# A change to a kernel

A Trainium2 kernel in raw Bass. Each change is traced through the code before it is run; then its result is given, and at the end why.

## The inputs

From the reference program:

~~~python
kernel_name = 'mk_flamingo_gated_d2_seqx_r8_9fe5d6'
~~~

The reference program's inputs, by name, type and shape:

~~~text
x: float32 [16, 64, 256]
ctx_512: float32 [16, 64, 64]
g_xattn: float32 [2]
g_ffn: float32 [2]
L0_xattn_Wq: float32 [2048, 256]
L0_xattn_w_kc_q: float32 [16, 128, 192]
L0_xattn_w_kc_kv: float32 [16, 128, 64]
L0_xattn_W_qr: float32 [16, 192, 64]
L0_xattn_W_kr: float32 [16, 64, 64]
L0_xattn_Wo: float32 [256, 2048]
L0_ffn_router_gate: float32 [8, 256]
L0_ffn_expert_gate_up: float32 [8, 256, 256]
L0_ffn_expert_down: float32 [8, 128, 256]
L1_xattn_Wq: float32 [2048, 256]
L1_xattn_w_kc_q: float32 [16, 128, 192]
L1_xattn_w_kc_kv: float32 [16, 128, 64]
L1_xattn_W_qr: float32 [16, 192, 64]
L1_xattn_W_kr: float32 [16, 64, 64]
L1_xattn_Wo: float32 [256, 2048]
L1_ffn_Wr: float32 [16, 256]
L1_ffn_bias: float32 [16]
L1_ffn_Wg: float32 [16, 256, 128]
L1_ffn_Wu: float32 [16, 256, 128]
L1_ffn_Wd: float32 [16, 128, 256]
L1_ffn_sWg: float32 [256, 128]
L1_ffn_sWu: float32 [256, 128]
L1_ffn_sWd: float32 [128, 256]
~~~

## The kernel

This version passes the check below. Parts that the changes do not touch are left out, as marked.

~~~python
from contextlib import ExitStack
import numpy as np
import concourse.bass as bass
from concourse import mybir
P = 128
NB, S, DM = 16, 64, 256
L, DC = 64, 64
H, K, DQ, R = 16, 128, 192, 64
HP = H // 2
TOK = NB * S
NT = TOK // P
NCH = DM // P
HALF = 512
E0, E1 = 8, 16
INTER = 128
EPS_LN, EPS_TOPK = 1e-5, 1e-9
RSQRT_GUESS = 0x5F3759DF
NEWTON_OPS = 12
BIG = 4.0
F32 = mybir.dt.float32
F32R = mybir.dt.float32r
I32 = mybir.dt.int32
ALU = mybir.AluOpType
ACT = mybir.ActivationFunctionType
AX = mybir.AxisListType.X
QH = DQ // 2
GU = 4 * INTER
PACKF = GU + DM
# ... lines 29 to 32 left out
def build(nc, x, kvT, kvTrot, kv, cosT, sinT, cosR, sinR, cosQ, sinQ, attn0, attn1, ffn0, ffn1,
          router0, router1, bias1, gates, ident_d, iota_d, out):
    with ExitStack() as ctx:
        def sb(name, shape, dt=F32):
            return ctx.enter_context(nc.sbuf_tensor(name, shape, dt))
        def split(name, shape):
            return [sb(f"{name}_{part}", shape, F32R) for part in ("hi", "lo")]
        def sem(name):
            return ctx.enter_context(nc.semaphore(name))
        X = sb("X", [P, NT, DM])
        xn = sb("xn", [P, NT, DM])
        xnT = sb("xnT", [P, NCH, TOK])
        xs = split("xs", [P, NCH, TOK])
        ident = sb("ident", [P, P])
        kbd = sb("kbd", [P, NB, 2 * L])
        vbd = sb("vbd", [P, NB, 2 * DC])
        W = [sb(f"W{u}", [P, max(PACK0, PACK1)]) for u in range(2)]
        WF = [sb(f"WF{u}", [P, PACKF]) for u in range(2)]
        stats = sb("stats", [P, NT, 6])
        meanvar = sb("meanvar", [P, NT, 2])
        rstd, varep, newton = sb("rstd", [P, NT]), sb("varep", [P, NT]), sb("newton", [P, NT])
        gate = sb("gate", [P, 4])
        tgate = sb("tgate", [P, 4])
        wr = [sb("wr0", [P, NCH, E0]), sb("wr1", [P, NCH, E1])]
        bias_s = sb("bias_s", [P, E1])
        iota = sb("iota", [P, E1])
        coef = sb("coef", [P, NT, E1 + 1])
        rt = [sb(f"rt{n}", [P, NT, E1]) for n in range(4)]
        rs = [sb(f"rs{n}", [P, NT]) for n in range(5)]
        cosT_s, sinT_s = sb("cosT_s", [P, L]), sb("sinT_s", [P, L])
        cosR_s, sinR_s = sb("cosR_s", [P, DC]), sb("sinR_s", [P, DC])
        cosQ_s, sinQ_s = sb("cosQ_s", [P, 3, S]), sb("sinQ_s", [P, 3, S])
        A = split("A", [P, NCH, 2 * DQ])
        qc = sb("qc", [P, 2, TOK])
        qs = sb("qs", [P, 2, TOK])
        qb = sb("qb", [P, 2, TOK])
        G = sb("G", [P, TOK])
        probs = sb("probs", [P, NT, 2, L])
        rowmax = sb("rowmax", [P, NT, 2])
        rowsum = sb("rowsum", [P, NT, 2])
        rowrec = sb("rowrec", [P, NT, 2])
        PT = sb("PT", [P, HP, TOK])
        N_sb = sb("N_sb", [P, HP, DM])
        Wp = sb("Wp", [P, 3, 2 * DC])
        T1 = sb("T1", [P, 2 * DC])
        M = split("M", [P, NCH, 2 * DC])
        kvT_s, kvTrot_s, kv_s = qc[:, 0, :], qc[:, 1, :], qs[:, 0, :]
        ropeA, ropeB = qb[:, 0, :], qb[:, 1, :]
        WG = [split(f"WG{u}", [P, GU]) for u in range(2)]
        WD = [split(f"WD{u}", [P, DM]) for u in range(2)]
        silu = sb("silu", [P, 2, HALF])
        hid = sb("hid", [P, 2, HALF])
        hT = [split(f"hT{u}", [P, TOK]) for u in range(2)]
        psum = [ctx.enter_context(nc.psum_tensor(f"ps{n}", [P, HALF], F32)) for n in range(8)]
        x_loaded = [sem(f"x_loaded{k}") for k in range(2)]
        const_loaded, kv_loaded, ident_loaded = sem("const_loaded"), sem("kv_loaded"), sem("ident_loaded")
        gate_ready, zeros_ready = sem("gate_ready"), sem("zeros_ready")
        kv_step, kv_ready = sem("kv_step"), sem("kv_ready")
# ... lines 91 to 101 left out
        class AttnSems:
            def __init__(s, n):
# ... lines 104 to 106 left out
                s.wp, s.wp_ev = sem(p + "wp"), sem(p + "wp_ev")
                s.t1, s.t1_ev = sem(p + "t1"), sem(p + "t1_ev")
                s.m, s.m_hi, s.m_ev = sem(p + "m"), sem(p + "m_hi"), sem(p + "m_ev")
                s.n, s.n_ev = sem(p + "n"), sem(p + "n_ev")
                s.q, s.q_ev = sem(p + "q"), sem(p + "q_ev")
                s.g, s.g_ev = sem(p + "g"), sem(p + "g_ev")
                s.s = sem(p + "s")
                s.max, s.sub = sem(p + "max"), sem(p + "sub")
                s.exp, s.sum = sem(p + "exp"), sem(p + "sum")
                s.rec, s.p = sem(p + "rec"), sem(p + "p")
                s.t, s.t_ev = sem(p + "t"), sem(p + "t_ev")
                s.c, s.c_ev = sem(p + "c"), sem(p + "c_ev")
                s.o, s.x = sem(p + "o"), sem(p + "x")
        class FfnSems:
            def __init__(s, n):
# ... lines 122 to 124 left out
                s.dhi, s.wd = sem(p + "dhi"), sem(p + "wd")
                s.logits, s.route, s.rexp = sem(p + "logits"), sem(p + "route"), sem(p + "rexp")
                s.gu = sem(p + "gu")
                s.silu, s.hid = sem(p + "silu"), sem(p + "hid")
                s.hhi, s.h = sem(p + "hhi"), sem(p + "h")
                s.d, s.x = sem(p + "d"), sem(p + "x")
        ln = [LnSems(n) for n in range(4)]
        at = [AttnSems(n) for n in range(2)]
        ff = [FfnSems(n) for n in range(2)]
        EXPERTS = [E0, E1 + 1]
        @block.sync
        def _(sp):
            def row(a, n):
                return a[bass.ds(n, 1)].rearrange("a p c -> (a p) c")
            xv = x.rearrange("(t p) d -> p t d", p=P)
            for k in range(2):
                sp.dma_start(X[:, 4 * k:4 * k + 4, :], xv[:, 4 * k:4 * k + 4, :]).then_inc(x_loaded[k], 16)
            sp.dma_start(ident[:], ident_d).then_inc(ident_loaded, 16)
            sp.dma_start(W[0][:, 0:PACK0], attn0[0]).then_inc(at[0].w[0], 16)
            for dst, src in ((kvT_s, kvT), (kvTrot_s, kvTrot), (kv_s, kv), (cosT_s[:], cosT),
                             (sinT_s[:], sinT), (cosR_s[:], cosR), (sinR_s[:], sinR)):
                sp.dma_start(dst, src).then_inc(kv_loaded, 16)
            for dst, src in ((cosQ_s[:], cosQ), (sinQ_s[:], sinQ), (gate[:], gates), (bias_s[:], bias1),
                             (iota[:], iota_d), (wr[0][:], router0), (wr[1][:], router1)):
                sp.dma_start(dst, src).then_inc(const_loaded, 16)
            sp.dma_start(W[1][:, 0:PACK0], attn0[1]).then_inc(at[0].w[1], 16)
            for u in range(2):
                sp.dma_start(WF[u][:], ffn0[u]).then_inc(ff[0].w[u], 16)
            with sp.Fori(0, HP // 2 - 1) as j:
                for u in range(2):
# ... lines 155 to 170 left out
            with sp.Fori(0, (EXPERTS[1] - 3) // 2) as j:
                for u in range(2):
                    sp.wait_ge(ff[1].wd, 2 * j + u + 1)
                    sp.dma_start(WF[u][:], row(ffn1, 2 * j + 2 + u)).then_inc(ff[1].w[u], 16)
            sp.wait_ge(ff[1].wd, EXPERTS[1] - 2)
            sp.dma_start(WF[0][:], ffn1[EXPERTS[1] - 1]).then_inc(ff[1].w[0], 16)
            ov = out.rearrange("(t p) d -> p t d", p=P)
            for t in range(NT):
                sp.wait_ge(ff[1].x, NT * (EXPERTS[1] - 1) + t + 1)
                sp.dma_start(ov[:, t, :], X[:, t, :]).then_inc(out_written, 16)
            sp.wait_ge(out_written, 16 * NT)
        @block.gpsimd
        def _(pool):
            nc.gpsimd.memset(vbd[:], 0.0).then_inc(zeros_ready, 1)
            nc.gpsimd.memset(kbd[:], 0.0).then_inc(zeros_ready, 1)
            nc.gpsimd.memset(coef[:], 1.0).then_inc(zeros_ready, 1)
            def normalise(s):
                with pool.Fori(0, HP) as i:
                    for h in range(2):
                        pool.wait_ge(s.rec, 2 * i + h + 1)
                        part = probs[:, 4 * h:4 * h + 4]
                        nc.gpsimd.tensor_tensor(
                            part, part, rowrec[:, 4 * h:4 * h + 4, :].unsqueeze(3).to_broadcast([P, 4, 2, L]),
                            ALU.mult).then_inc(s.p, 1)
            def split_weights(n):
                s = ff[n]
                def gate_up(e, u):
                    pool.wait_ge(s.ghi, e + 1)
                    nc.gpsimd.tensor_tensor(WG[u][1][:], WF[u][:, 0:GU], WG[u][0][:].bitcast(F32),
                                            ALU.subtract).then_inc(s.wg, 1)
                def down(e, u):
                    pool.wait_ge(s.dhi, e + 1)
                    nc.gpsimd.tensor_tensor(WD[u][1][:], WF[u][:, GU:PACKF], WD[u][0][:].bitcast(F32),
                                            ALU.subtract).then_inc(s.wd, 1)
# ... lines 205 to 214 left out
                    gate_up(e, e % 2)
                    down(e - 1, (e - 1) % 2)
                down(EXPERTS[n] - 1, (EXPERTS[n] - 1) % 2)
            normalise(at[0])
            split_weights(0)
            normalise(at[1])
            split_weights(1)
        @block.tensor
        def _(pe):
            def product(dst, lhs, rhs, start=True, stop=True):
                nc.tensor.matmul(dst, lhs[0], rhs[0], start=start, stop=False)
                nc.tensor.matmul(dst, lhs[0], rhs[1], start=False, stop=False)
                return nc.tensor.matmul(dst, lhs[1], rhs[0], start=False, stop=stop)
            def cut(parts, *index):
                return [part[index] for part in parts]
            def transpose_tiles(n, g, banks):
                for b in range(2):
                    for k in range(2):
# ... lines 233 to 251 left out
            def scores(s, i):
                for h in range(2):
# ... lines 254 to 260 left out
                    last.then_inc(s.s, 1)
            def transposes(s, i, banks):
                for h in range(2):
                    pe.wait_ge(s.p, 2 * i + h + 1)
                    for t in range(4):
                        last = nc.tensor.transpose(psum[banks[h]][:, t * P:(t + 1) * P],
                                                   probs[:, 4 * h + t].rearrange("p a l -> p (a l)"), ident[:])
                    last.then_inc(s.t, 1)
            def context_and_output(s):
                pe.wait_ge(s.t_ev, 2 * HP)
                for b in range(NB):
                    if b >= 8:
                        pe.wait_ge(s.c_ev, b - 7)
                    nc.tensor.matmul(psum[b % 8][:, :], vbd[:, b, :], PT[:, :, b * S:(b + 1) * S],
                                     start=True, stop=True).then_inc(s.c, 1)
                pe.wait_ge(s.n_ev, HP)
                for t in range(NT):
                    pe.wait_ge(s.c_ev, max(2 * t + 2, t + 9))
                    for p in range(HP):
                        last = nc.tensor.matmul(psum[t][:, 0:DM], PT[:, p, t * P:(t + 1) * P], N_sb[:, p, :],
                                                start=(p == 0), stop=(p == HP - 1))
                    last.then_inc(s.o, 1)
            def attention0():
                s = at[0]
# ... lines 285 to 301 left out
                def body(i, u, count, first=False, final=False):
# ... lines 303 to 333 left out
                                                        start=(k == 0), stop=(k == 2))
                        last.then_inc(s.g, 1)
                    if first:
                        pe.wait_ge(kv_ready, 2)
                    else:
                        pe.wait_ge(s.t_ev, 2 * i)
                    scores(s, i)
                pe.wait_ge(s.w[0], 16)
# ... lines 342 to 344 left out
                    body(2 * j + 1, 1, j + 1)
                    body(2 * j + 2, 0, j + 2)
                body(HP - 1, 1, HP // 2, final=True)
                transposes(s, HP - 1, (6, 7))
                context_and_output(s)
            def attention1():
                s = at[1]
# ... lines 352 to 371 left out
                def body(i, u, count, first=False, final=False):
# ... lines 373 to 396 left out
                    if not final:
                        pe.wait_ge(s.t1_ev, i + 2)
                        m(W[1 - u])
                    if not first:
                        pe.wait_ge(s.t_ev, 2 * i)
                body(0, 0, 1, first=True)
                with pe.Fori(0, HP // 2 - 1) as j:
                    body(2 * j + 1, 1, j + 1)
                    body(2 * j + 2, 0, j + 2)
                body(HP - 1, 1, HP // 2, final=True)
                transposes(s, HP - 1, (0, 1))
                context_and_output(s)
            def first_score_weights():
                s = at[1]
# ... lines 411 to 445 left out
                def down(i, u, first=False):
                    pe.wait_ge(s.wd, i + 1)
                    for t in range(NT):
                        if t % 4 == 0:
                            pe.wait_ge(s.h, 2 * i + t // 4 + 1)
                        if t % 2 == 0 and not first:
                            pe.wait_ge(s.x, NT * (i - 1) + t + 2)
                        last = product(psum[4 + t // 2][:, (t % 2) * DM:(t % 2 + 1) * DM],
                                       cut(hT[u], slice(None), slice(t * P, (t + 1) * P)), cut(WD[u], slice(None)))
                        if t % 2:
                            last.then_inc(s.d, 1)
# ... lines 457 to 493 left out
        def _(act):
            def copy(dst, src):
                return nc.scalar.activation(dst, src, ACT.Copy)
            def transposed_tiles(n, g, banks):
                for b in range(2):
# ... lines 499 to 501 left out
                    if n % 2:
                        copy(xnT[:, :, tk], src)
                    copy(xs[0][:, :, tk], src).then_inc(ln[n].hi, 1)
            def exps(s, i, h):
                act.wait_ge(s.sub, 2 * i + h + 1)
                part = probs[:, 4 * h:4 * h + 4]
                nc.scalar.activation(part, part, ACT.Exp).then_inc(s.exp, 1)
            def queries(s, i):
                for h in range(2):
                    act.wait_ge(s.g, 2 * i + h + 1)
                    copy(G[:, h * HALF:(h + 1) * HALF], psum[4 + h][:]).then_inc(s.g_ev, 1)
            def transposed(s, i, banks):
                for h in range(2):
                    act.wait_ge(s.t, 2 * i + h + 1)
                    copy(PT[:, bass.ds(i, 1), h * HALF:(h + 1) * HALF].rearrange("p a t -> p (a t)"),
                         psum[banks[h]][:]).then_inc(s.t_ev, 1)
            def out_weights(s, i, bank):
                act.wait_ge(s.n, i + 1)
                copy(N_sb[:, bass.ds(i, 1), :].rearrange("p a t -> p (a t)"), psum[bank][:, 0:DM]).then_inc(s.n_ev, 1)
            def score_weights(s, i, bank, rows, sets):
                act.wait_ge(s.wp, i + 1)
                copy(Wp[0:rows, 0:sets, :],
                     psum[bank][0:rows, 0:sets * P].rearrange("p (c d) -> p c d", c=sets)).then_inc(s.wp_ev, 1)
            def context(s):
                for b in range(NB):
                    act.wait_ge(s.c, b + 1)
                    copy(PT[:, :, b * S:(b + 1) * S],
                         psum[b % 8][:].rearrange("p (h s) -> p h s", h=HP)).then_inc(s.c_ev, 1)
            def gate_up_upper(n, e, u, count):
                act.wait_ge(ff[n].w[u], 16 * count)
                copy(WG[u][0][:], WF[u][:, 0:GU]).then_inc(ff[n].ghi, 1)
            def down_upper(n, u):
                copy(WD[u][0][:], WF[u][:, GU:PACKF]).then_inc(ff[n].dhi, 1)
            def first_experts(n):
                for e in range(2):
                    gate_up_upper(n, e, e, 1)
                    down_upper(n, e)
            def attention0():
                s = at[0]
                def query_weights(i):
                    for c in range(NCH):
                        act.wait_ge(s.a, 2 * i + c + 1)
                        copy(A[0][:, c, :], psum[c][:, 0:2 * DQ]).then_inc(s.a_hi, 1)
                def body(i, first=False, final=False):
                    if not first:
                        exps(s, i - 1, 0)
                        exps(s, i - 1, 1)
                        transposed(s, i - 1, (6, 7))
                    if not final:
                        query_weights(i + 1)
                    score_weights(s, i, 3, P, 3)
                    out_weights(s, i, 2)
                    queries(s, i)
                query_weights(0)
                transposed_tiles(0, 1, (6, 7))
                body(0, first=True)
                with act.Fori(1, HP - 1) as i:
                    body(i)
                first_experts(0)
                body(HP - 1, final=True)
                exps(s, HP - 1, 0)
                exps(s, HP - 1, 1)
                transposed(s, HP - 1, (6, 7))
                context(s)
            def t1_and_m(i, which):
                s = at[1]
                if which == 0:
                    act.wait_ge(s.t1, i + 1)
                    copy(T1[:], psum[3][:, 0:2 * DC]).then_inc(s.t1_ev, 1)
                else:
                    act.wait_ge(s.m, i + 1)
                    copy(M[0][:], psum[3][:, 0:4 * DC].rearrange("p (c r) -> p c r", c=NCH)).then_inc(s.m_hi, 1)
            def attention1():
                s = at[1]
                def body(i, first=False, final=False):
                    if not final:
                        score_weights(s, i + 1, 2, QH, 2)
                    if not first:
                        exps(s, i - 1, 0)
                        exps(s, i - 1, 1)
                    else:
                        transposed_tiles(2, 1, (6, 7))
                    queries(s, i)
                    if not final:
                        t1_and_m(i + 1, 0)
                    out_weights(s, i, 2)
                    if not first:
                        transposed(s, i - 1, (0, 1))
                    if not final:
                        t1_and_m(i + 1, 1)
                body(0, first=True)
                with act.Fori(1, HP - 1) as i:
                    body(i)
                first_experts(1)
                body(HP - 1, final=True)
                exps(s, HP - 1, 0)
                exps(s, HP - 1, 1)
                transposed(s, HP - 1, (0, 1))
                context(s)
            def experts(n):
                s = ff[n]
                nr = (E0, E1)[n]
                def gates(i, h, first=False):
                    act.wait_ge(s.gu, 4 * i + 2 * h + 1)
                    if not first:
                        act.wait_ge(s.hid, 2 * i + h - 1)
                    nc.scalar.activation(silu[:, h, :], psum[2 * h][:], ACT.Silu).then_inc(s.silu, 1)
                def hidden_upper(i, u, h):
                    act.wait_ge(s.hid, 2 * i + h + 1)
                    copy(hT[u][0][:, h * HALF:(h + 1) * HALF], hid[:, h, :]).then_inc(s.hhi, 1)
                def body(i, u, count, first=False, gu=True, d=True):
                    gates(i, 0, first)
                    if first:
                        transposed_tiles(2 * n + 1, 1, (6, 7))
                    gates(i, 1, first)
                    if gu:
                        act.wait_ge(s.gu, 4 * i + 4)
                        gate_up_upper(n, i + 2, u, count)
                    hidden_upper(i, u, 0)
                    hidden_upper(i, u, 1)
                    if d and not first:
                        act.wait_ge(s.d, NT // 2 * i)
                        down_upper(n, 1 - u)
# ... lines 625 to 648 left out
        def _(dve):
            V = nc.vector
            def normalise(n, g, arrived, lower=None):
# ... lines 652 to 675 left out
                for t in tiles:
                    V.tensor_scalar(xn[:, t, :], X[:, t, :], meanvar[:, t, 0:1], rstd[:, t:t + 1],
                                    ALU.subtract, ALU.mult).then_inc(s.xn, 1)
            def lower_part(n, g, banks):
                for b in range(2):
                    dve.wait_ge(ln[n].hi, 2 * g + b + 1)
                    tk = slice((4 * g + 2 * b) * P, (4 * g + 2 * b + 2) * P)
                    V.tensor_tensor(xs[1][:, :, tk], psum[banks[b]][:].rearrange("p (c k) -> p c k", c=NCH),
                                    xs[0][:, :, tk].bitcast(F32), ALU.subtract).then_inc(ln[n].lo, 1)
            def layer_norm(n, arrived, banks):
                normalise(n, 0, arrived)
                normalise(n, 1, arrived, lower=lambda: lower_part(n, 0, banks))
            def rope_context():
                dve.wait_ge(kv_loaded, 16 * 7)
                nb, hd = NB, DC // 2
                def by_b(a):
                    return a.rearrange("p (b l) -> p b l", b=nb)
                def wide(tbl):
                    return tbl.unsqueeze(1).to_broadcast([P, nb, tbl.shape[1]])
                V.tensor_tensor(by_b(ropeA), by_b(kvT_s), wide(cosT_s[:]), ALU.mult).then_inc(kv_step, 1)
                V.tensor_tensor(by_b(ropeB), by_b(kvTrot_s), wide(sinT_s[:]), ALU.mult).then_inc(kv_step, 1)
                dve.wait_ge(kv_step, 2)
                dve.wait_ge(zeros_ready, 2)
                V.tensor_tensor(kbd[0:DC, :, 0:L], by_b(ropeA)[0:DC], by_b(ropeB)[0:DC], ALU.add).then_inc(kv_step, 1)
                V.tensor_tensor(kbd[DC:P, :, L:2 * L], by_b(ropeA)[DC:P], by_b(ropeB)[DC:P], ALU.add)\
                    .then_inc(kv_ready, 1)
                dve.wait_ge(kv_step, 3)
                dve.wait_ge(kv_ready, 1)
                V.tensor_tensor(by_b(ropeA), by_b(kv_s), wide(cosR_s[:]), ALU.mult).then_inc(kv_step, 1)
                for lo, hi in ((0, hd), (hd, 0)):
                    V.tensor_tensor(by_b(ropeB)[:, :, lo:lo + hd], by_b(kv_s)[:, :, hi:hi + hd],
                                    wide(sinR_s[:, lo:lo + hd]), ALU.mult).then_inc(kv_step, 1)
                dve.wait_ge(kv_step, 6)
                V.tensor_tensor(vbd[0:L, :, 0:DC], by_b(ropeA)[0:L], by_b(ropeB)[0:L], ALU.add).then_inc(kv_step, 1)
                V.tensor_tensor(vbd[L:P, :, DC:2 * DC], by_b(ropeA)[L:P], by_b(ropeB)[L:P], ALU.add)\
                    .then_inc(kv_ready, 1)
                dve.wait_ge(kv_step, 7)
                dve.wait_ge(kv_ready, 2)
            def softmax_shift(s, i):
                for h in range(2):
                    dve.wait_ge(s.s, 2 * i + h + 1)
                    sc = psum[6 + h][:].rearrange("p (t a l) -> p t a l", t=4, a=2)
                    mx = rowmax[:, 4 * h:4 * h + 4, :]
                    V.tensor_reduce(mx, sc, AX, ALU.max).then_inc(s.max, 1)
                    dve.wait_ge(s.max, 2 * i + h + 1)
                    V.tensor_tensor(probs[:, 4 * h:4 * h + 4], sc, mx.unsqueeze(3).to_broadcast([P, 4, 2, L]),
                                    ALU.subtract).then_inc(s.sub, 1)
            def softmax_sums(s, i):
                for h in range(2):
                    dve.wait_ge(s.exp, 2 * i + h + 1)
                    V.tensor_reduce(rowsum[:, 4 * h:4 * h + 4, :], probs[:, 4 * h:4 * h + 4], AX, ALU.add)\
                        .then_inc(s.sum, 1)
                for h in range(2):
                    dve.wait_ge(s.sum, 2 * i + h + 1)
                    V.reciprocal(rowrec[:, 4 * h:4 * h + 4, :], rowsum[:, 4 * h:4 * h + 4, :]).then_inc(s.rec, 1)
            def add_output(s, g, t):
                dve.wait_ge(s.o, t + 1)
                V.scalar_tensor_tensor(X[:, t, :], psum[t][:, 0:DM], tgate[:, g:g + 1], X[:, t, :],
                                       ALU.mult, ALU.add).then_inc(s.x, 1)
                dve.wait_ge(s.x, t + 1)
            def attention0():
                s = at[0]
                def query_weights_lower(i):
                    for c in range(NCH):
                        dve.wait_ge(s.a_hi, 2 * i + c + 1)
                        V.tensor_tensor(A[1][:, c, :], psum[c][:, 0:2 * DQ], A[0][:, c, :].bitcast(F32),
                                        ALU.subtract).then_inc(s.a_ev, 1)
                def rope(i, n):
                    h, j = divmod(n, 3)
                    dve.wait_ge(s.q, 6 * i + n + 1)
                    tk = slice(h * HALF, (h + 1) * HALF)
                    def times(dst, half, tbl):
                        return V.tensor_tensor(dst.rearrange("p (b s) -> p b s", s=S),
                                               psum[n][half, :].rearrange("p (b s) -> p b s", s=S),
                                               tbl[half, j, :].unsqueeze(1).to_broadcast([dst.shape[0], HALF // S, S]),
                                               ALU.mult)
                    if j < 2:
                        times(qc[:, j, tk], slice(0, P), cosQ_s)
                        last = times(qs[:, j, tk], slice(0, P), sinQ_s)
                    else:
                        for a in range(2):
                            src = slice(a * S, (a + 1) * S)
                            times(qb[0:S, a, tk], src, cosQ_s)
                            last = times(qb[S:P, a, tk], src, sinQ_s)
                    last.then_inc(s.q_ev, 1)
                def body(i, first=False, final=False):
                    if not first:
                        softmax_shift(s, i - 1)
                    for n in range(3):
                        rope(i, n)
                    if not first:
                        softmax_sums(s, i - 1)
                    else:
                        normalise(0, 1, lambda t: dve.wait_ge(x_loaded[1], 16))
                        lower_part(0, 1, (6, 7))
                    for n in range(3, 6):
                        rope(i, n)
                    if not final:
                        query_weights_lower(i + 1)
                query_weights_lower(0)
                body(0, first=True)
                with dve.Fori(1, HP - 1) as i:
                    body(i)
                body(HP - 1, final=True)
                softmax_shift(s, HP - 1)
                softmax_sums(s, HP - 1)
            def m_lower(i):
                s = at[1]
                dve.wait_ge(s.m_hi, i + 1)
                V.tensor_tensor(M[1][:], psum[3][:, 0:4 * DC].rearrange("p (c r) -> p c r", c=NCH),
                                M[0][:].bitcast(F32), ALU.subtract).then_inc(s.m_ev, 1)
            def attention1():
                s = at[1]
                m_lower(1)
                with dve.Fori(0, HP - 2) as i:
                    softmax_shift(s, i)
                    softmax_sums(s, i)
                    m_lower(i + 2)
                for i in (HP - 2, HP - 1):
                    softmax_shift(s, i)
                    softmax_sums(s, i)
            def routing(n):
                s, nr, g = ff[n], (E0, E1)[n], 2 + n
                a, b, c, d = (r[:, :, 0:nr] for r in rt)
# ... lines 800 to 804 left out
                def link(op):
                    count[0] += 1
                    op.then_inc(step, 1)
                    dve.wait_ge(step, count[0])
                dve.wait_ge(s.logits, 1)
# ... lines 810 to 840 left out
            def expert_add(n, i, t, chain=False):
                s = ff[n]
                dve.wait_ge(s.d, NT // 2 * i + t // 2 + 1)
                if not isinstance(i, int) or i > 0:
                    dve.wait_ge(s.x, NT * (i - 1) + t + 1)
                V.scalar_tensor_tensor(X[:, t, :], psum[4 + t // 2][:, (t % 2) * DM:(t % 2 + 1) * DM],
                                       coef[:, t, bass.ds(i, 1)], X[:, t, :], ALU.mult, ALU.add).then_inc(s.x, 1)
                if chain:
                    dve.wait_ge(s.x, NT * i + t + 1)
            def experts(n):
                s, ne = ff[n], EXPERTS[n]
                def hidden(i, u):
                    for h in range(2):
                        dve.wait_ge(s.gu, 4 * i + 2 * h + 2)
                        dve.wait_ge(s.silu, 2 * i + h + 1)
                        V.tensor_tensor(hid[:, h, :], silu[:, h, :], psum[2 * h + 1][:], ALU.mult).then_inc(s.hid, 1)
                    for h in range(2):
                        dve.wait_ge(s.hhi, 2 * i + h + 1)
                        V.tensor_tensor(hT[u][1][:, h * HALF:(h + 1) * HALF], hid[:, h, :],
                                        hT[u][0][:, h * HALF:(h + 1) * HALF].bitcast(F32),
                                        ALU.subtract).then_inc(s.h, 1)
                def add(i):
                    for t in range(NT):
                        expert_add(n, i, t)
                lower_part(2 * n + 1, 1, (6, 7))
                hidden(0, 0)
                routing(n)
                hidden(1, 1)
                add(0)
                with dve.Fori(0, (ne - 2) // 2) as j:
                    for k in range(2):
                        hidden(2 * j + 2 + k, k)
                        add(2 * j + 1 + k)
                if ne % 2:
                    hidden(ne - 1, 0)
                    add(ne - 2)
            normalise(0, 0, lambda t: dve.wait_ge(x_loaded[0], 16))
            lower_part(0, 0, (6, 7))
            rope_context()
            dve.wait_ge(const_loaded, 16 * 7)
            attention0()
            dve.wait_ge(gate_ready, 1)
            dve.wait_ge(zeros_ready, 3)
            layer_norm(1, lambda t: add_output(at[0], 0, t), (0, 1))
            experts(0)
            normalise(2, 0, lambda t: expert_add(0, EXPERTS[0] - 1, t, chain=True))
# ... lines 887 to 904 left out
    hd = DC // 2
# ... lines 906 to 917 left out
    half = DQ // 2
# ... lines 919 to 937 left out
        rt = lambda w: np.transpose(w, (0, 1, 3, 2)).reshape(HP, P, -1)
# ... lines 939 to 962 left out
def kernel(**inputs):
# ... lines 964 to 967 left out
    aps = {k: nc.dram_tensor(k, v.shape, F32, kind="ExternalInput").ap() for k, v in arrays.items()}
    out = nc.dram_tensor("out", (TOK, DM), F32, kind="ExternalOutput").ap()
# ... lines 970 to 973 left out
~~~

## The check

Each version is built for the chip and then run in the instruction-level simulator with its race detector on. The run must end, and the outputs must be finite and agree with the reference within bounds. A version can fail by a data race, a semaphore race, a deadlock, NaN or inf, wrong values, a read of memory that it has not written, or a refusal by the build. The simulator fills memory that was never written with NaN and refuses most reads of bytes that still belong to an earlier tile.

## Change 1, to the kernel above

~~~diff
--- before.py
+++ after.py
@@ -40,24 +40,22 @@
         def sem(name):
             return ctx.enter_context(nc.semaphore(name))
         X = sb("X", [P, NT, DM])
-        xn = sb("xn", [P, NT, DM])
-        xnT = sb("xnT", [P, NCH, TOK])
         xs = split("xs", [P, NCH, TOK])
         ident = sb("ident", [P, P])
         kbd = sb("kbd", [P, NB, 2 * L])
-        vbd = sb("vbd", [P, NB, 2 * DC])
+        vbd = split("vbd", [P, NB, 2 * DC])
         W = [sb(f"W{u}", [P, max(PACK0, PACK1)]) for u in range(2)]
         WF = [sb(f"WF{u}", [P, PACKF]) for u in range(2)]
         stats = sb("stats", [P, NT, 6])
         meanvar = sb("meanvar", [P, NT, 2])
         rstd, varep, newton = sb("rstd", [P, NT]), sb("varep", [P, NT]), sb("newton", [P, NT])
         gate = sb("gate", [P, 4])
+        rope_done = sb("rope_done", [P, 1])
         tgate = sb("tgate", [P, 4])
         wr = [sb("wr0", [P, NCH, E0]), sb("wr1", [P, NCH, E1])]
         bias_s = sb("bias_s", [P, E1])
         iota = sb("iota", [P, E1])
         coef = sb("coef", [P, NT, E1 + 1])
-        rt = [sb(f"rt{n}", [P, NT, E1]) for n in range(4)]
         rs = [sb(f"rs{n}", [P, NT]) for n in range(5)]
         cosT_s, sinT_s = sb("cosT_s", [P, L]), sb("sinT_s", [P, L])
         cosR_s, sinR_s = sb("cosR_s", [P, DC]), sb("sinR_s", [P, DC])
@@ -71,20 +69,23 @@
         rowmax = sb("rowmax", [P, NT, 2])
         rowsum = sb("rowsum", [P, NT, 2])
         rowrec = sb("rowrec", [P, NT, 2])
-        PT = sb("PT", [P, HP, TOK])
-        N_sb = sb("N_sb", [P, HP, DM])
+        PT = split("PT", [P, HP, TOK])
+        N = split("N", [P, HP, DM])
         Wp = sb("Wp", [P, 3, 2 * DC])
         T1 = sb("T1", [P, 2 * DC])
-        M = split("M", [P, NCH, 2 * DC])
+        M = [part[:, :, 0:2 * DC] for part in A]
         kvT_s, kvTrot_s, kv_s = qc[:, 0, :], qc[:, 1, :], qs[:, 0, :]
-        ropeA, ropeB = qb[:, 0, :], qb[:, 1, :]
+        ropeA, ropeB = qs[:, 1, :], G[:]
+        xn = qb[:].rearrange("p a (t d) -> p (a t) d", d=DM)
+        xnT = qs
+        hid = qc[:, 0, :].rearrange("p (h t) -> p h t", h=2)
+        silu = qc[:, 1, :].rearrange("p (h t) -> p h t", h=2)
+        hT = [[part[:, u, :] for part in PT] for u in range(2)]
+        rt = [probs[:, n, :, :].rearrange("p a (t e) -> p (a t) e", e=E1) for n in range(4)]
         WG = [split(f"WG{u}", [P, GU]) for u in range(2)]
         WD = [split(f"WD{u}", [P, DM]) for u in range(2)]
-        silu = sb("silu", [P, 2, HALF])
-        hid = sb("hid", [P, 2, HALF])
-        hT = [split(f"hT{u}", [P, TOK]) for u in range(2)]
         psum = [ctx.enter_context(nc.psum_tensor(f"ps{n}", [P, HALF], F32)) for n in range(8)]
-        x_loaded = [sem(f"x_loaded{k}") for k in range(2)]
+        x_loaded = [sem(f"x_loaded{k}") for k in range(4)]
         const_loaded, kv_loaded, ident_loaded = sem("const_loaded"), sem("kv_loaded"), sem("ident_loaded")
         gate_ready, zeros_ready = sem("gate_ready"), sem("zeros_ready")
         kv_step, kv_ready = sem("kv_step"), sem("kv_ready")
@@ -107,15 +108,15 @@
                 s.wp, s.wp_ev = sem(p + "wp"), sem(p + "wp_ev")
                 s.t1, s.t1_ev = sem(p + "t1"), sem(p + "t1_ev")
                 s.m, s.m_hi, s.m_ev = sem(p + "m"), sem(p + "m_hi"), sem(p + "m_ev")
-                s.n, s.n_ev = sem(p + "n"), sem(p + "n_ev")
+                s.n, s.n_hi, s.n_ev = sem(p + "n"), sem(p + "n_hi"), sem(p + "n_ev")
                 s.q, s.q_ev = sem(p + "q"), sem(p + "q_ev")
                 s.g, s.g_ev = sem(p + "g"), sem(p + "g_ev")
                 s.s = sem(p + "s")
                 s.max, s.sub = sem(p + "max"), sem(p + "sub")
                 s.exp, s.sum = sem(p + "exp"), sem(p + "sum")
                 s.rec, s.p = sem(p + "rec"), sem(p + "p")
-                s.t, s.t_ev = sem(p + "t"), sem(p + "t_ev")
-                s.c, s.c_ev = sem(p + "c"), sem(p + "c_ev")
+                s.t, s.t_hi, s.t_ev = sem(p + "t"), sem(p + "t_hi"), sem(p + "t_ev")
+                s.c, s.c_hi, s.c_ev = sem(p + "c"), sem(p + "c_hi"), sem(p + "c_ev")
                 s.o, s.x = sem(p + "o"), sem(p + "x")
         class FfnSems:
             def __init__(s, n):
@@ -125,7 +126,7 @@
                 s.dhi, s.wd = sem(p + "dhi"), sem(p + "wd")
                 s.logits, s.route, s.rexp = sem(p + "logits"), sem(p + "route"), sem(p + "rexp")
                 s.gu = sem(p + "gu")
-                s.silu, s.hid = sem(p + "silu"), sem(p + "hid")
+                s.tanh, s.silu, s.hid = sem(p + "tanh"), sem(p + "silu"), sem(p + "hid")
                 s.hhi, s.h = sem(p + "hhi"), sem(p + "h")
                 s.d, s.x = sem(p + "d"), sem(p + "x")
         ln = [LnSems(n) for n in range(4)]
@@ -137,9 +138,10 @@
             def row(a, n):
                 return a[bass.ds(n, 1)].rearrange("a p c -> (a p) c")
             xv = x.rearrange("(t p) d -> p t d", p=P)
-            for k in range(2):
-                sp.dma_start(X[:, 4 * k:4 * k + 4, :], xv[:, 4 * k:4 * k + 4, :]).then_inc(x_loaded[k], 16)
-            sp.dma_start(ident[:], ident_d).then_inc(ident_loaded, 16)
+            for k in range(4):
+                sp.dma_start(X[:, 2 * k:2 * k + 2, :], xv[:, 2 * k:2 * k + 2, :]).then_inc(x_loaded[k], 16)
+                if k == 1:
+                    sp.dma_start(ident[:], ident_d).then_inc(ident_loaded, 16)
             sp.dma_start(W[0][:, 0:PACK0], attn0[0]).then_inc(at[0].w[0], 16)
             for dst, src in ((kvT_s, kvT), (kvTrot_s, kvTrot), (kv_s, kv), (cosT_s[:], cosT),
                              (sinT_s[:], sinT), (cosR_s[:], cosR), (sinR_s[:], sinR)):
@@ -181,9 +183,38 @@
             sp.wait_ge(out_written, 16 * NT)
         @block.gpsimd
         def _(pool):
-            nc.gpsimd.memset(vbd[:], 0.0).then_inc(zeros_ready, 1)
-            nc.gpsimd.memset(kbd[:], 0.0).then_inc(zeros_ready, 1)
-            nc.gpsimd.memset(coef[:], 1.0).then_inc(zeros_ready, 1)
+            G = nc.gpsimd
+            G.memset(kbd[:], 0.0).then_inc(zeros_ready, 1)
+            for part in vbd:
+                G.memset(part[:].bitcast(F32), 0.0).then_inc(zeros_ready, 1)
+            G.memset(coef[:], 1.0).then_inc(zeros_ready, 1)
+            def rope_context():
+                hd = DC // 2
+                count = [0]
+                def step(*ops):
+                    for op in ops:
+                        op.then_inc(kv_step, 1)
+                    count[0] += len(ops)
+                    pool.wait_ge(kv_step, count[0])
+                def by_b(a):
+                    return a.rearrange("p (b l) -> p b l", b=NB)
+                def wide(tbl):
+                    return tbl.unsqueeze(1).to_broadcast([P, NB, tbl.shape[1]])
+                pool.wait_ge(kv_loaded, 16 * 7)
+                pool.wait_ge(zeros_ready, 3)
+                step(G.tensor_tensor(by_b(ropeA), by_b(kvT_s), wide(cosT_s[:]), ALU.mult),
+                     G.tensor_tensor(by_b(ropeB), by_b(kvTrot_s), wide(sinT_s[:]), ALU.mult))
+                step(G.tensor_tensor(kbd[0:DC, :, 0:L], by_b(ropeA)[0:DC], by_b(ropeB)[0:DC], ALU.add),
+                     G.tensor_tensor(kbd[DC:P, :, L:2 * L], by_b(ropeA)[DC:P], by_b(ropeB)[DC:P], ALU.add))
+                step(G.tensor_tensor(by_b(ropeA), by_b(kv_s), wide(cosR_s[:]), ALU.mult),
+                     *[G.tensor_tensor(by_b(ropeB)[:, :, lo:lo + hd], by_b(kv_s)[:, :, hi:hi + hd],
+                                       wide(sinR_s[:, lo:lo + hd]), ALU.mult) for lo, hi in ((0, hd), (hd, 0))])
+                step(G.tensor_tensor(ropeA, ropeA, ropeB, ALU.add))
+                for half, cols in ((slice(0, L), slice(0, DC)), (slice(L, P), slice(DC, 2 * DC))):
+                    step(G.tensor_copy(vbd[0][half, :, cols], by_b(ropeA)[half]))
+                    step(G.tensor_tensor(vbd[1][half, :, cols], by_b(ropeA)[half],
+                                         vbd[0][half, :, cols].bitcast(F32), ALU.subtract))
+                G.memset(rope_done[:], 0.0).then_inc(kv_ready, 1)
             def normalise(s):
                 with pool.Fori(0, HP) as i:
                     for h in range(2):
@@ -215,6 +246,7 @@
                     gate_up(e, e % 2)
                     down(e - 1, (e - 1) % 2)
                 down(EXPERTS[n] - 1, (EXPERTS[n] - 1) % 2)
+            rope_context()
             normalise(at[0])
             split_weights(0)
             normalise(at[1])
@@ -266,19 +298,27 @@
                         last = nc.tensor.transpose(psum[banks[h]][:, t * P:(t + 1) * P],
                                                    probs[:, 4 * h + t].rearrange("p a l -> p (a l)"), ident[:])
                     last.then_inc(s.t, 1)
+            def context(b, pairs):
+                cols = slice(pairs.start * S, pairs.stop * S)
+                return product(psum[b % 8][:, cols], cut(vbd, slice(None), b),
+                               cut(PT, slice(None), pairs, slice(b * S, (b + 1) * S)))
             def context_and_output(s):
+                early = 6
+                pe.wait_ge(s.t_ev, 2 * HP - 2)
+                for b in range(early):
+                    context(b, slice(0, HP - 1))
+                transposes(s, HP - 1, (6, 7))
                 pe.wait_ge(s.t_ev, 2 * HP)
                 for b in range(NB):
                     if b >= 8:
                         pe.wait_ge(s.c_ev, b - 7)
-                    nc.tensor.matmul(psum[b % 8][:, :], vbd[:, b, :], PT[:, :, b * S:(b + 1) * S],
-                                     start=True, stop=True).then_inc(s.c, 1)
+                    context(b, slice(HP - 1, HP) if b < early else slice(0, HP)).then_inc(s.c, 1)
                 pe.wait_ge(s.n_ev, HP)
                 for t in range(NT):
                     pe.wait_ge(s.c_ev, max(2 * t + 2, t + 9))
                     for p in range(HP):
-                        last = nc.tensor.matmul(psum[t][:, 0:DM], PT[:, p, t * P:(t + 1) * P], N_sb[:, p, :],
-                                                start=(p == 0), stop=(p == HP - 1))
+                        last = product(psum[t][:, 0:DM], cut(PT, slice(None), p, slice(t * P, (t + 1) * P)),
+                                       cut(N, slice(None), p), start=(p == 0), stop=(p == HP - 1))
                     last.then_inc(s.o, 1)
             def attention0():
                 s = at[0]
@@ -334,7 +374,7 @@
                                                         start=(k == 0), stop=(k == 2))
                         last.then_inc(s.g, 1)
                     if first:
-                        pe.wait_ge(kv_ready, 2)
+                        pe.wait_ge(kv_ready, 1)
                     else:
                         pe.wait_ge(s.t_ev, 2 * i)
                     scores(s, i)
@@ -345,7 +385,6 @@
                     body(2 * j + 1, 1, j + 1)
                     body(2 * j + 2, 0, j + 2)
                 body(HP - 1, 1, HP // 2, final=True)
-                transposes(s, HP - 1, (6, 7))
                 context_and_output(s)
             def attention1():
                 s = at[1]
@@ -397,14 +436,11 @@
                     if not final:
                         pe.wait_ge(s.t1_ev, i + 2)
                         m(W[1 - u])
-                    if not first:
-                        pe.wait_ge(s.t_ev, 2 * i)
                 body(0, 0, 1, first=True)
                 with pe.Fori(0, HP // 2 - 1) as j:
                     body(2 * j + 1, 1, j + 1)
                     body(2 * j + 2, 0, j + 2)
                 body(HP - 1, 1, HP // 2, final=True)
-                transposes(s, HP - 1, (0, 1))
                 context_and_output(s)
             def first_score_weights():
                 s = at[1]
@@ -513,11 +549,11 @@
             def transposed(s, i, banks):
                 for h in range(2):
                     act.wait_ge(s.t, 2 * i + h + 1)
-                    copy(PT[:, bass.ds(i, 1), h * HALF:(h + 1) * HALF].rearrange("p a t -> p (a t)"),
-                         psum[banks[h]][:]).then_inc(s.t_ev, 1)
+                    copy(PT[0][:, bass.ds(i, 1), h * HALF:(h + 1) * HALF].rearrange("p a t -> p (a t)"),
+                         psum[banks[h]][:]).then_inc(s.t_hi, 1)
             def out_weights(s, i, bank):
                 act.wait_ge(s.n, i + 1)
-                copy(N_sb[:, bass.ds(i, 1), :].rearrange("p a t -> p (a t)"), psum[bank][:, 0:DM]).then_inc(s.n_ev, 1)
+                copy(N[0][:, bass.ds(i, 1), :].rearrange("p a t -> p (a t)"), psum[bank][:, 0:DM]).then_inc(s.n_hi, 1)
             def score_weights(s, i, bank, rows, sets):
                 act.wait_ge(s.wp, i + 1)
                 copy(Wp[0:rows, 0:sets, :],
@@ -525,8 +561,8 @@
             def context(s):
                 for b in range(NB):
                     act.wait_ge(s.c, b + 1)
-                    copy(PT[:, :, b * S:(b + 1) * S],
-                         psum[b % 8][:].rearrange("p (h s) -> p h s", h=HP)).then_inc(s.c_ev, 1)
+                    copy(PT[0][:, :, b * S:(b + 1) * S],
+                         psum[b % 8][:].rearrange("p (h s) -> p h s", h=HP)).then_inc(s.c_hi, 1)
             def gate_up_upper(n, e, u, count):
                 act.wait_ge(ff[n].w[u], 16 * count)
                 copy(WG[u][0][:], WF[u][:, 0:GU]).then_inc(ff[n].ghi, 1)
@@ -570,7 +606,7 @@
                     copy(T1[:], psum[3][:, 0:2 * DC]).then_inc(s.t1_ev, 1)
                 else:
                     act.wait_ge(s.m, i + 1)
-                    copy(M[0][:], psum[3][:, 0:4 * DC].rearrange("p (c r) -> p c r", c=NCH)).then_inc(s.m_hi, 1)
+                    copy(M[0], psum[3][:, 0:4 * DC].rearrange("p (c r) -> p c r", c=NCH)).then_inc(s.m_hi, 1)
             def attention1():
                 s = at[1]
                 def body(i, first=False, final=False):
@@ -596,7 +632,7 @@
                 body(HP - 1, final=True)
                 exps(s, HP - 1, 0)
                 exps(s, HP - 1, 1)
-                transposed(s, HP - 1, (0, 1))
+                transposed(s, HP - 1, (6, 7))
                 context(s)
             def experts(n):
                 s = ff[n]
@@ -605,7 +641,7 @@
                     act.wait_ge(s.gu, 4 * i + 2 * h + 1)
                     if not first:
                         act.wait_ge(s.hid, 2 * i + h - 1)
-                    nc.scalar.activation(silu[:, h, :], psum[2 * h][:], ACT.Silu).then_inc(s.silu, 1)
+                    nc.scalar.activation(silu[:, h, :], psum[2 * h][:], ACT.Tanh, scale=0.5).then_inc(s.tanh, 1)
                 def hidden_upper(i, u, h):
                     act.wait_ge(s.hid, 2 * i + h + 1)
                     copy(hT[u][0][:, h * HALF:(h + 1) * HALF], hid[:, h, :]).then_inc(s.hhi, 1)
@@ -685,32 +721,22 @@
             def layer_norm(n, arrived, banks):
                 normalise(n, 0, arrived)
                 normalise(n, 1, arrived, lower=lambda: lower_part(n, 0, banks))
-            def rope_context():
-                dve.wait_ge(kv_loaded, 16 * 7)
-                nb, hd = NB, DC // 2
-                def by_b(a):
-                    return a.rearrange("p (b l) -> p b l", b=nb)
-                def wide(tbl):
-                    return tbl.unsqueeze(1).to_broadcast([P, nb, tbl.shape[1]])
-                V.tensor_tensor(by_b(ropeA), by_b(kvT_s), wide(cosT_s[:]), ALU.mult).then_inc(kv_step, 1)
-                V.tensor_tensor(by_b(ropeB), by_b(kvTrot_s), wide(sinT_s[:]), ALU.mult).then_inc(kv_step, 1)
-                dve.wait_ge(kv_step, 2)
-                dve.wait_ge(zeros_ready, 2)
-                V.tensor_tensor(kbd[0:DC, :, 0:L], by_b(ropeA)[0:DC], by_b(ropeB)[0:DC], ALU.add).then_inc(kv_step, 1)
-                V.tensor_tensor(kbd[DC:P, :, L:2 * L], by_b(ropeA)[DC:P], by_b(ropeB)[DC:P], ALU.add)\
-                    .then_inc(kv_ready, 1)
-                dve.wait_ge(kv_step, 3)
-                dve.wait_ge(kv_ready, 1)
-                V.tensor_tensor(by_b(ropeA), by_b(kv_s), wide(cosR_s[:]), ALU.mult).then_inc(kv_step, 1)
-                for lo, hi in ((0, hd), (hd, 0)):
-                    V.tensor_tensor(by_b(ropeB)[:, :, lo:lo + hd], by_b(kv_s)[:, :, hi:hi + hd],
-                                    wide(sinR_s[:, lo:lo + hd]), ALU.mult).then_inc(kv_step, 1)
-                dve.wait_ge(kv_step, 6)
-                V.tensor_tensor(vbd[0:L, :, 0:DC], by_b(ropeA)[0:L], by_b(ropeB)[0:L], ALU.add).then_inc(kv_step, 1)
-                V.tensor_tensor(vbd[L:P, :, DC:2 * DC], by_b(ropeA)[L:P], by_b(ropeB)[L:P], ALU.add)\
-                    .then_inc(kv_ready, 1)
-                dve.wait_ge(kv_step, 7)
-                dve.wait_ge(kv_ready, 2)
+            def lower(dst, src, upper, done):
+                V.tensor_tensor(dst, src, upper.bitcast(F32), ALU.subtract).then_inc(done, 1)
+            def transposed_lower(s, i, banks):
+                for h in range(2):
+                    dve.wait_ge(s.t_hi, 2 * i + h + 1)
+                    hi, lo = (part[:, bass.ds(i, 1), h * HALF:(h + 1) * HALF].rearrange("p a t -> p (a t)") for part in PT)
+                    lower(lo, psum[banks[h]][:], hi, s.t_ev)
+            def out_weights_lower(s, i, bank):
+                dve.wait_ge(s.n_hi, i + 1)
+                hi, lo = (part[:, bass.ds(i, 1), :].rearrange("p a t -> p (a t)") for part in N)
+                lower(lo, psum[bank][:, 0:DM], hi, s.n_ev)
+            def context_lower(s):
+                for b in range(NB):
+                    dve.wait_ge(s.c_hi, b + 1)
+                    hi, lo = (part[:, :, b * S:(b + 1) * S] for part in PT)
+                    lower(lo, psum[b % 8][:].rearrange("p (h s) -> p h s", h=HP), hi, s.c_ev)
             def softmax_shift(s, i):
                 for h in range(2):
                     dve.wait_ge(s.s, 2 * i + h + 1)
@@ -761,39 +787,48 @@
                 def body(i, first=False, final=False):
                     if not first:
                         softmax_shift(s, i - 1)
-                    for n in range(3):
+                    rope(i, 0)
+                    if not first:
+                        softmax_sums(s, i - 1)
+                    rope(i, 1)
+                    rope(i, 2)
+                    for n in range(3, 6):
                         rope(i, n)
                     if not first:
-                        softmax_sums(s, i - 1)
-                    else:
-                        normalise(0, 1, lambda t: dve.wait_ge(x_loaded[1], 16))
-                        lower_part(0, 1, (6, 7))
-                    for n in range(3, 6):
-                        rope(i, n)
+                        transposed_lower(s, i - 1, (6, 7))
                     if not final:
                         query_weights_lower(i + 1)
+                    out_weights_lower(s, i, 2)
                 query_weights_lower(0)
+                lower_part(0, 1, (6, 7))
+                dve.wait_ge(const_loaded, 16 * 7)
+                dve.wait_ge(kv_ready, 1)
                 body(0, first=True)
                 with dve.Fori(1, HP - 1) as i:
                     body(i)
                 body(HP - 1, final=True)
                 softmax_shift(s, HP - 1)
                 softmax_sums(s, HP - 1)
+                transposed_lower(s, HP - 1, (6, 7))
+                context_lower(s)
             def m_lower(i):
                 s = at[1]
                 dve.wait_ge(s.m_hi, i + 1)
-                V.tensor_tensor(M[1][:], psum[3][:, 0:4 * DC].rearrange("p (c r) -> p c r", c=NCH),
-                                M[0][:].bitcast(F32), ALU.subtract).then_inc(s.m_ev, 1)
+                V.tensor_tensor(M[1], psum[3][:, 0:4 * DC].rearrange("p (c r) -> p c r", c=NCH),
+                                M[0].bitcast(F32), ALU.subtract).then_inc(s.m_ev, 1)
             def attention1():
                 s = at[1]
-                m_lower(1)
-                with dve.Fori(0, HP - 2) as i:
+                out_weights_lower(s, 0, 2)
+                with dve.Fori(0, HP - 1) as i:
                     softmax_shift(s, i)
+                    m_lower(i + 1)
                     softmax_sums(s, i)
-                    m_lower(i + 2)
-                for i in (HP - 2, HP - 1):
-                    softmax_shift(s, i)
-                    softmax_sums(s, i)
+                    out_weights_lower(s, i + 1, 2)
+                    transposed_lower(s, i, (0, 1))
+                softmax_shift(s, HP - 1)
+                softmax_sums(s, HP - 1)
+                transposed_lower(s, HP - 1, (6, 7))
+                context_lower(s)
             def routing(n):
                 s, nr, g = ff[n], (E0, E1)[n], 2 + n
                 a, b, c, d = (r[:, :, 0:nr] for r in rt)
@@ -852,8 +887,12 @@
                 def hidden(i, u):
                     for h in range(2):
                         dve.wait_ge(s.gu, 4 * i + 2 * h + 2)
+                        dve.wait_ge(s.tanh, 2 * i + h + 1)
+                        V.scalar_tensor_tensor(silu[:, h, :], silu[:, h, :], 1.0, psum[2 * h][:], ALU.add,
+                                               ALU.mult).then_inc(s.silu, 1)
                         dve.wait_ge(s.silu, 2 * i + h + 1)
-                        V.tensor_tensor(hid[:, h, :], silu[:, h, :], psum[2 * h + 1][:], ALU.mult).then_inc(s.hid, 1)
+                        V.scalar_tensor_tensor(hid[:, h, :], silu[:, h, :], 0.5, psum[2 * h + 1][:], ALU.mult,
+                                               ALU.mult).then_inc(s.hid, 1)
                     for h in range(2):
                         dve.wait_ge(s.hhi, 2 * i + h + 1)
                         V.tensor_tensor(hT[u][1][:, h * HALF:(h + 1) * HALF], hid[:, h, :],
@@ -874,13 +913,10 @@
                 if ne % 2:
                     hidden(ne - 1, 0)
                     add(ne - 2)
-            normalise(0, 0, lambda t: dve.wait_ge(x_loaded[0], 16))
-            lower_part(0, 0, (6, 7))
-            rope_context()
-            dve.wait_ge(const_loaded, 16 * 7)
+            layer_norm(0, lambda t: dve.wait_ge(x_loaded[t // 2], 16), (6, 7))
             attention0()
             dve.wait_ge(gate_ready, 1)
-            dve.wait_ge(zeros_ready, 3)
+            dve.wait_ge(zeros_ready, 4)
             layer_norm(1, lambda t: add_output(at[0], 0, t), (0, 1))
             experts(0)
             normalise(2, 0, lambda t: expert_add(0, EXPERTS[0] - 1, t, chain=True))
~~~

### Trace

1. Hunks in order.
- Buffers: `xn`, `xnT`, `rt`, `M`, `silu`, `hid`, `hT` become views of `qb`, `qs`, `probs`, `A`, `qc`, `PT`. `vbd`, `PT` and `N` become F32R hi/lo pairs. `ropeA`/`ropeB` move to `qs[:,1]`/`G`. `rope_done` is new and `x_loaded` has four semaphores.
- Semaphores: `n_hi`, `t_hi`, `c_hi` and `tanh` are new.
- sync: X arrives in four DMAs.
- gpsimd: four memsets, then `rope_context` moved from DVE, ending in `kv_ready` = 1.
- tensor: `context` uses `product`. Six early contexts go to banks 0..5 before `transposes(s, HP - 1, (6, 7))`. The `t_ev` wait at the end of attention1's body goes.
- scalar: `transposed`, `out_weights` and `context` write the hi halves and signal `*_hi`. `Silu` becomes `Tanh` with scale 0.5. The last attention1 transposes use banks 6,7.
- vector: lower parts for PT, N and context signal `t_ev`, `n_ev`, `c_ev`. The attention bodies are reordered and SiLU is completed from tanh.

2. Shapes of the views. `qb` is [128,2,1024]; with d=256 each half gives t=4, so `xn` is [128,8,256]. `probs[:, n]` is [128,2,64]; with e=16 it gives [128,8,16] for `rt`. `qc[:,0]` as (h t) with h=2 is [128,2,512]. `part[:, :, 0:2 * DC]` of A is [128,2,128], equal to the old M. All are legal.

3. Space. Added: vbd 8192, PT 32768, N 8192, which is 49152 bytes plus 4. Removed: xn 8192, xnT 8192, M 2048, silu 4096, hid 4096, hT 16384, rt 2048, which is 45056. Net growth is 4 KiB per partition. `PACK0`/`PACK1` are in left-out lines, so the total cannot be formed. The printed buffers come to about 190 KiB without W, against about 208 KiB usable.

4. Pool rope. Does shadowing `G` break `ropeB`? `ropeB = G[:]` is evaluated in `build`, and `G = nc.gpsimd` is local to the gpsimd function. Waits: `zeros_ready` 3 covers kbd and both vbd parts. The `kv_step` targets run 2, 4, 7, 8, 9, 10, 11, 12, and each wait follows all increments issued so far. The Trainium skill's GPSIMD page warns that consecutive Pool instructions are no barrier between Q7 cores; here every dependent step waits on the semaphore. The final memset increments `kv_ready` after the wait for 12. No operand is in PSUM. DVE waits `kv_ready` 1 before `body(0)` overwrites `qc`/`qs`. Closed.

5. G is ropeB, and ACT writes G in `queries(s, 0)`. It waits `s.g`, whose matmuls consume the latents that DVE ropes only after its `kv_ready` wait (the query and g lines are partly left out). `xn` in `qb`: `rope` writes `qb` after `lower_part(0, 1, (6, 7))`, which waits for the ACT copies of the PE transposes. Closed.

6. FFN. In `hidden`, DVE waits `tanh`, computes (tanh+1)*gate in place, increments `silu` and waits for it, then multiplies by 0.5 and up. This is gate*sigmoid(gate)*up, the same as SiLU. `s.silu` now comes from DVE after its read of bank 2h, so a PE wait on DVE's later `s.h` covers both readers. ACT rewrites `silu[:, h]` only after `hid` reaches 2i+h-1, which is the previous expert's half h. Each scalar_tensor_tensor has one PSUM input. hT over PT pairs 0,1: the output matmuls finish before LN's adds, which wait `s.o`. Closed.

7. Context in two parts. For b=0, `slice(0, 7)` writes columns 0:448 with start. Later `slice(7, 8)` writes 448:512 with start, clearing the bank's bits but not its data. The first group is complete, so its values stay. b=6,7 use banks 6,7 after `t_ev` 16. For b=8, `c_ev` 1 now comes after both ACT's and DVE's read of bank 0. Output t=7 waits `c_ev` 16. Closed.

8. Attention1 order. DVE iteration i: `softmax_shift(i)`, `m_lower(i + 1)`, `softmax_sums(i)`, `out_weights_lower(i + 1)`, `transposed_lower(i)`. Trip 0: M(1) follows N(0) on ACT, and DVE has done N(0) first. Middle trip 3: N(4) precedes transposed(3) on ACT and likewise on DVE. Last trip 6: N(7), then PT(6). The removed wait on `t_ev` 2i protected banks 0,1. The next transposes there wait `s.p` 2i+h+1, which needs `rec(i)` issued on DVE after `transposed_lower(i-1)`. The PE body is partly left out, but no cycle shows.

9. Early contexts in attention1: the PE waits `t_ev` 14, which DVE signals from `transposed_lower(6)`. That instruction follows `out_weights_lower(7)` on DVE, so bank 2, holding N(7), has been read before `context(2, ...)` writes it. Closed for attention1.

10. The same question in attention0: who has read bank 2 when `context(2, ...)` starts? DVE `body(7, final=True)` issues ropes 0..5, `transposed_lower(s, 6, (6, 7))`, raising `t_ev` to 14, and only then `out_weights_lower(s, 7, 2)`, which waits `n_hi` 8 and reads `psum[2][:, 0:DM]`. The order is the reverse of attention1. `t_ev` 14 therefore says nothing about this read.

11. PE side of that point. After `scores(s, 7)`, `context_and_output` waits `pe.wait_ge(s.t_ev, 2 * HP - 2)`, already met before scores, and issues `context(b, slice(0, HP - 1))` for b=0..5. b=2 writes psum[2] columns 0:448, over the N(7) columns 0:256. `pe.wait_ge(s.n_ev, HP)` stands only after all contexts. ACT's read of bank 2 is ordered, since `out_weights(7)` precedes `queries(7)`, which scores consumes. The DVE read is signalled only by `n_ev` 8; later DVE signals (`max`, `sub`, then `p`) are waited for only in `transposes(s, HP - 1, ...)`, after the early contexts.

12. Could an unprinted wait close it? The PE body of attention0 is partly left out. A wait that frees bank 2 for the next head's third query product would ask for the previous heads' `n_ev`, at most 7 in body 7. Only a wait for 8 after n(7) in the same body would help, and no printed line shows one. Before the change `t_ev` 16 from ACT covered the bank, because ACT did both reads.

13. Other banks in the same place: 0,1 were last read by ropes before g; 3 by `score_weights` before g; 4,5 by `queries` before scores. Only bank 2 is open. The PSUM page of the Trainium skill says a TensorE write against a VectorE access to one bank and quadrant is a collision, and the chip does not arbitrate.

14. Weighing: the reshaped views, Pool rope, SiLU and attention1 order close on the printed lines. The left-out PE body and the space total stay uncertain. The one fault found is in attention0: the PE's early `context(2, ...)` write to bank 2 is unordered with DVE's `out_weights_lower(s, 7, 2)` read. The forecast is a data race on that bank.

Verdict before the run: it fails with a data race (chance of passing: 36 in 100).

### Result

The version failed with a data race.

~~~text
PsumBankConflict: PSUM bank conflict (core 0): PE WRITE(ps2) and the earlier DVE READ(ps2) both use PSUM bank 2, partitions 0-31, and nothing orders them: the earlier instruction is DVE instruction #274 and engine PE is only synchronized with DVE instructions through #273.
Prior Instruction I-3285 : DVE TensorTensor wait:S[at0_n_hi]>=8 out=[dt.float32r@N_lo_set+1792:[[2048, 128], [1, 256]]] in=[dt.float32@ps2_set:[[512, 128], [1, 256]], dt.float32@N_hi_set+1792:[[2048, 128], [1, 256]]] op=AluOpType.subtract  update:S[at0_n_ev]++1
Current Instruction I-834 :  PE Matmult out=[dt.float32@ps2_set:[[512, 128], [1, 448]]] in=[dt.float32r@PT_hi_set+128:[[8192, 128], [1024, 7], [1, 64]], dt.float32r@vbd_hi_set+256:[[2048, 128], [1, 128]]] start_tensor_calc=True stop_tensor_calc=False tile_size=(128, 128) tile_position=(0, 0) 
~~~

## Trying a fix

Steps 10 and 11 found this fault. DVE #274 is `out_weights_lower(s, 7, 2)` in attention0, waiting `at0_n_hi` 8 and raising `n_ev`. The PE write of 448 columns is `context(2, slice(0, HP - 1))`, ordered only through #273. The early contexts need `n_ev` 8 before them.

~~~diff
--- before.py
+++ after.py
@@ -306,4 +306,5 @@
                 early = 6
                 pe.wait_ge(s.t_ev, 2 * HP - 2)
+                pe.wait_ge(s.n_ev, HP)
                 for b in range(early):
                     context(b, slice(0, HP - 1))
@@ -314,5 +315,4 @@
                         pe.wait_ge(s.c_ev, b - 7)
                     context(b, slice(HP - 1, HP) if b < early else slice(0, HP)).then_inc(s.c, 1)
-                pe.wait_ge(s.n_ev, HP)
                 for t in range(NT):
                     pe.wait_ge(s.c_ev, max(2 * t + 2, t + 9))
~~~

`n_ev` 8 follows the DVE read of bank 2, and the moved wait also still covers the output matmuls. DVE reaches that read in both attentions before it needs the early contexts or the last transposes, so no cycle arises. No buffer or count changes. The remaining risk is a second fault in attention1 or the experts, whose PE bodies are partly left out. Chance of passing: 77 in 100.

The patched version passed the check.

The pass confirms that `n_ev` 8 before the early contexts orders the bank 2 read, and that nothing else in the check fails; the patched version was not run on a chip. The patch cures the fault and keeps the early contexts. It gives up the overlap of contexts 0 and 1, in banks 0 and 1, with that read. In attention1 the moved wait adds no order, since `t_ev` 14 already follows the read.

## Why change 1 failed

A TensorE write and a VectorE read of one PSUM bank and quadrant must be ordered, by the PSUM page of the Trainium skill. A chip could be harmed (not run): overlap raises `PSUM_COLLISION` and can give wrong data, and a matmul that lands first replaces N before its lower part is taken. Before the change ACT alone read N from bank 2, ahead of its last `transposed`, so `t_ev` 16 covered the bank.

The trace in hindsight. Steps 10 and 11 decided it. Step 11 is false in "later DVE signals (`max`, `sub`, then `p`)": `s.p` is incremented by gpsimd in `normalise`; of the three, `max` and `sub` are DVE's. The finding stands. Steps 5, 6, 8, 12 and 13 rested partly on left-out PE lines. The failing run settles step 12's doubt: no hidden wait orders the read before the matmul. The patched version passed, so the space total of step 3 and the views, Pool rope and attention1 order hold in the simulator.

To carry over. When an evacuation is split between two engines and later matmuls are hoisted into the same bank, check that the PE's waits cover every read of each bank, through the read's own increment or one ordered after it, as `t_ev` 14 is in attention1; a semaphore raised earlier on that reader's queue does not cover the read.
